# A change to a kernel

A Trainium2 kernel in raw Bass. Each change is traced through the code before it is run; then its result is given, and at the end why.

## The inputs

From the reference program:

~~~python
kernel_name = 'mk_lm_tower_d2_tok_ids4096_r4_b8214f'
~~~

The reference program's inputs, by name, type and shape:

~~~text
x: int32 [2, 1024]
L0_tok_dim_embedding: float32 [50257, 8]
L0_tok_compatibility: float32 [8, 8]
L0_attn_Wq: float32 [1024, 1024]
L0_attn_Wk: float32 [1024, 256]
L0_attn_Wv: float32 [1024, 256]
L0_attn_Wo: float32 [1024, 1024]
L0_ffn_W_base: float32 [1024, 1024]
L0_ffn_b_base: float32 [1024]
L0_ffn_W_router: float32 [8, 1024]
L0_ffn_A: float32 [8, 16, 1024]
L0_ffn_B: float32 [8, 1024, 16]
L1_attn_Wq: float32 [1024, 1024]
L1_attn_Wk: float32 [256, 1024]
L1_attn_Wv: float32 [256, 1024]
L1_attn_Wo: float32 [1024, 1024]
L1_ffn_A: float32 [8, 16, 1024]
L1_ffn_B: float32 [8, 1024, 16]
L1_ffn_Wr: float32 [8, 1024]
L1_ffn_br: float32 [8]
~~~

## The kernel

This version passes the check below. Parts that the changes do not touch are left out, as marked.

~~~python
from contextlib import ExitStack
from itertools import count
import concourse.bass as bass
from concourse import mybir
ALU = mybir.AluOpType
ACT = mybir.ActivationFunctionType
AX_X = mybir.AxisListType.X
F32 = mybir.dt.float32
BF16 = mybir.dt.bfloat16
I32 = mybir.dt.int32
U32 = mybir.dt.uint32
ds = bass.ds
P = 128
B = 2
T = 1024
D = 1024
NT = B * T // P
TT = T // P
KD = D // P
H = 32
HKV = 8
G = H // HKV
DH = D // H
HALF = DH // 2
# ... lines 25 to 33 stand in the diff
R = 16
ER = NE * R
# ... lines 36 to 39 left out
AIM = KEEP - 3.5
MASKED = -1e18
TAKEN = -3e38
SEG = TT * (TT + 1) // 2 * P
NS = 2 * (TT - 1)
# ... lines 45 to 53 left out
def chunks(n, size=BANK):
    return [(a, min(size, n - a)) for a in range(0, n, size)]
def over_tiles(eng, step, peeled=1):
# ... lines 57 to 65 left out
    for _ in range(steps):
# ... lines 67 to 87 left out
        self.ident, self.bias, self.rope, self.arrived, self.LOADED = ident, bias, rope, arrived, loaded
# ... lines 89 to 92 left out
def token_map(nc, ids, embedding, compat, const, h_dram, w, w_in, w_dram, same, next_h, next_h_in):
    with ExitStack() as ctx:
        sb = lambda n, s, d=F32: ctx.enter_context(nc.sbuf_tensor(n, s, d))
        ps = lambda n, s: ctx.enter_context(nc.psum_tensor(n, s, F32))
        sem = lambda n: ctx.enter_context(nc.semaphore(n))
        idx = sb("tok_idx", [P, NT], I32)
        rows = sb("tok_rows", [P, NT, C])
# ... lines 100 to 103 left out
        ident, same_in = same.ident, same.arrived
# ... lines 105 to 109 left out
        ps_t = ps_h.rearrange("p a c -> p (a c)")[:, 4 * BANK:8 * BANK]
        GROUPS = P // DH
        ids_in, const_in, rows_in = sem("t_ids_in"), sem("t_const_in"), sem("t_rows_in")
        shifted, exped, prob_ready = sem("t_shifted"), sem("t_exped"), sem("t_prob_ready")
# ... lines 114 to 116 left out
        with nc.Block() as block:
            @block.gpsimd
            def _(pool):
                pool.dma_start(idx[:, :], ids).then_inc(ids_in, 16)
                pool.wait_ge(ids_in, 16)
                for j in range(NT):
                    nc.gpsimd.indirect_dma_start(
                        out=rows[:, j, :], out_offset=None, in_=embedding,
                        in_offset=bass.IndirectOffsetOnAxis(ap=idx[:, j:j + 1].bitcast(U32), axis=0),
                    ).then_inc(rows_in, 16)
            @block.sync
            def _(sp):
                same.load(sp, const)
                sp.wait_ge(cleared, 1)
                for r in range(GROUPS):
                    sp.dma_start(cmat[:, r * DH:r * DH + C], compat).then_inc(const_in, 16)
                for k in range(KD):
                    sp.dma_start(w[:, k, :], w_dram[k * P:(k + 1) * P, :]).then_inc(w_in[k], 16)
                for j in range(NT):
                    sp.wait_ge(h_ready, j + 1)
                    sp.dma_start(h_dram[j * P:(j + 1) * P, :], hout[:, j % 4, :]).then_inc(stored[j % 4], 16)
                    if j in (NT - 4, NT - 3):
                        k = j - (NT - 4)
                        sp.wait_ge(stored[k], 16)
                        sp.dma_start(next_h[:, k, :], h_dram[k * P:(k + 1) * P, :]).then_inc(next_h_in[k], 16)
                for k in range(4):
                    sp.wait_ge(stored[k], 16 * (NT // 4))
            @block.vector
            def _(dve):
# ... lines 146 to 170 left out
            def _(pe):
                pe.wait_ge(same_in, same.LOADED)
                pe.wait_ge(const_in, 16 * GROUPS)
                pe.wait_ge(prob_ready, 1)
# ... lines 175 to 183 left out
                for j in range(0, NT, 2):
                    if j >= 4:
                        pe.wait_ge(h_ready, j - 2)
                    for r in range(GROUPS):
                        t, a = j + r // 2, r % 2 * BANK
                        s0 = (t // TT) * T + a
                        m = nc.tensor.matmul(ps_h[:, t % 4, a:a + BANK], pcT[r * DH:r * DH + C, t * P:(t + 1) * P],
                                             pT[r * DH:r * DH + C, s0:s0 + BANK], start=True, stop=True,
                                             tile_position=(r * DH, 0))
# ... lines 193 to 195 left out
            def _(act):
                act.wait_ge(shifted, 1)
                nc.scalar.activation(rows[:, :, :], prob[:, :, :], ACT.Exp).then_inc(exped, 1)
                for j in range(NT):
                    act.wait_ge(map_done, j + 1)
                    if j >= 4:
                        act.wait_ge(stored[j % 4], 16 * (j // 4))
                    nc.scalar.activation(hout[:, j % 4, :], ps_h[:, j % 4, :], ACT.Tanh,
                                         scale=0.5).then_inc(h_ready, 1)
NUMBERS = count()
def wait_alone(eng, sem, value, met, met_value):
    if isinstance(value, int):
        eng.wait_ge(sem, value)
        return
    with eng.register(f"target_{next(NUMBERS)}") as target:
        eng.reg_mov(target, value)
        eng.wait_ge(met, met_value)
        eng.wait_ge(sem, target)
def project(nc, tag, w_in, use, same, h_dram, qk_dram, v_dram, w, h, h_in, rot, hn, ahead):
    with ExitStack() as ctx:
        sb = lambda n, s, d=F32: ctx.enter_context(nc.sbuf_tensor(tag + n, s, d))
        ps = lambda n, s: ctx.enter_context(nc.psum_tensor(tag + n, s, F32))
        sem = lambda n: ctx.enter_context(nc.semaphore(tag + n))
        ident, rope, const_in = same.ident, same.rope, same.arrived
# ... lines 220 to 237 stand in the diff
        v_rows = v_dram.rearrange("p (g c) -> p g c", g=HKV)
        with nc.Block() as block:
            @block.sync
            def _(sp):
                def load(j, par):
                    wait_alone(sp, hn_ready, j + 1, const_in, same.LOADED)
                    h_at = j * P + 2 * P
                    sp.dma_start(h[:, par, :], h_dram[ds(h_at, P), :]).then_inc(h_in[par], 16)
                def store_v(j, par):
                    wait_alone(sp, v_ready, j + 1, const_in, same.LOADED)
                    v_at = j * DH
                    sp.dma_start(v_rows[:, :, ds(v_at, DH)],
                                 v[:, par, :].rearrange("p (g c) -> p g c", g=HKV)).then_inc(v_out[par], 16)
                def store_qk(j, par):
# ... lines 252 to 258 stand in the diff
                    if not (isinstance(j, int) and j == 0):
                        store_qk(j - 1, 1 - par)
                step(0, 0)
# ... lines 262 to 265 left out
                for x in (*qk_out, *v_out):
                    sp.wait_ge(x, 16 * (TT // 2))
# ... lines 268 to 275 left out
            def _(pe):
# ... lines 277 to 283 left out
                def qkv(j, par, n):
                    if n == 0:
                        pe.wait_ge(hT_ready, j + 1)
                    if not (isinstance(j, int) and j == 0):
                        pe.wait_ge(rope_done, j * 3 + (n - 2))
                        if n == 2:
                            pe.wait_ge(v_ready, j)
                    for k in range(KD):
                        if isinstance(j, int) and j == 0 and n == 0:
                            pe.wait_ge(w_in[k], 16 * use)
                        m = nc.tensor.matmul(ps_qkv[:, n * BANK:(n + 1) * BANK], hT[:, par, k * P:(k + 1) * P],
# ... lines 295 to 309 stand in the diff
                    qkv(j, par, 1)
                    if not last:
                        row_transposes(j + 1, 1 - par)
                    qkv(j, par, 2)
# ... lines 314 to 320 stand in the diff
            @block.scalar
            def _(act):
                def row_evac(j, par):
                    act.wait_ge(hT_done, j + 1)
                    if not (isinstance(j, int) and j < 2):
                        act.wait_ge(qkv_done, j * 3 - 3)
                    for a, n in chunks(D):
                        m = nc.scalar.copy(hT[:, par, a:a + n], ps_h[:, a:a + n])
                    m.then_inc(hT_ready, 1)
# ... lines 330 to 336 stand in the diff
                    if not first:
                        if not (isinstance(j, int) and j < 3):
                            stored(j - 1, 1 - par, qk_out)
                        qk_evac(j - 1, 1 - par)
                def stored(j, par, sems):
                    act.wait_ge(sems[par], (j - par) * 8)
                row_evac(0, 0)
                step(0, 0, True, False)
                step(1, 1, False, False)
                step(2, 0, False, False)
                with act.Fori(0, (NT - 4) // 2) as r:
                    for c in (3, 4):
                        step(r * 2 + c, c % 2, False, False)
# ... lines 350 to 377 stand in the diff
                    if isinstance(j, int):
                        dve.wait_ge(h_in[par], 16 * (j // 2 + 1))
# ... lines 380 to 385 left out
                def rotate(j, par, n):
                    heads = (BANK if n < 2 else QK - 2 * BANK) // DH
# ... lines 388 to 394 stand in the diff
                    pos = (j % TT) * (2 * DH)
                    which = n // 2
# ... lines 397 to 402 left out
                    nc.vector.tensor_tensor(rot[:, par, a:e], rot[:, par, a:e], half[:, n, 0:e - a],
                                            ALU.add).then_inc(rope_done, 1)
                def step(j, par, first, last):
                    if not last:
                        norm(j + 1, 1 - par)
                    for n in range(3):
                        rotate(j, par, n)
                    if not (isinstance(j, int) and j < 2):
# ... lines 411 to 417 stand in the diff
                step(2, 0, False, False)
                with dve.Fori(0, (NT - 4) // 2) as r:
# ... lines 420 to 422 left out
def load_queries_keys(sp, gi, q, k, qk_dram, arrived, wait=None):
    g, b = gi % HKV, gi // HKV
# ... lines 425 to 436 stand in the diff
    if wait is not None:
        wait()
    sp.dma_start(v, v_dram[:, ds(v_at, TT * DH)]).then_inc(arrived, 16)
def store_strips(sp, gi, y, o, o_dram, done, wait):
    g, b = gi % HKV, gi // HKV
    wait()
    for m in range(2):
        c_at, t_at = g * P + (2 * y + m) * DH, b * T
        sp.dma_start(o_dram[ds(c_at, DH), ds(t_at, T)].rearrange("d (h c) -> h d c", h=2),
                     o[2 * m * DH:(2 * m + 2) * DH, :]).then_inc(done, 16)
def store_turned(sp, gi, o, o_dram, done, wait):
    g, b = gi % HKV, gi // HKV
    c_at, t_at = g * P, b * T
    wait()
    sp.dma_start(o_dram[ds(c_at, P), ds(t_at, T)], o).then_inc(done, 16)
def wait_met(eng, sem, value):
    if not (isinstance(value, int) and value <= 0):
        eng.wait_ge(sem, value)
def attention(nc, same, q, k, v, group_in, qk_dram, v_dram, o_dram, ahead):
    GROUPS = B * HKV
    LOOPS = GROUPS // 2
    PAIRED = ((7, 0), (6, 1), (5, 2), (4, 3))
    UPG = len(PAIRED)
    UNITS = 2 * UPG
    SPU = 2 * G
    STEPS = UNITS * SPU
    WIDE = TT + 1
# ... lines 464 to 470 stand in the diff
            for i in PAIRED[u % UPG]:
                for m in range(G):
# ... lines 473 to 477 left out
    with ExitStack() as ctx:
        sb = lambda n, s, d=F32: ctx.enter_context(nc.sbuf_tensor("a0_" + n, s, d))
        ps = lambda n, s: ctx.enter_context(nc.psum_tensor("a0_" + n, s, F32))
        sem = lambda n: ctx.enter_context(nc.semaphore("a0_" + n))
        ident, bias_f, const_in = same.ident, same.bias, same.arrived
        ident_b, bias_b = sb("ident_b", [P, P], BF16), sb("bias_b", [P, P], BF16)
        x_neg = sb("x_neg", [P, 4, T])
        prob = sb("prob", [P, 2, T])
        probT = sb("probT", [P, 2, G, WIDE * P])
        shift = sb("shift", [P, 4])
        total, inv = sb("total", [P, 2, SPU]), sb("inv", [P, 2, SPU])
# ... lines 489 to 495 stand in the diff
        inv_ready, wide_ready, pv_done = sem("inv_ready"), sem("wide_ready"), sem("pv_done")
        invT_ready, o_ready = sem("invT_ready"), sem("o_ready")
# ... lines 498 to 505 left out
        with nc.Block() as block:
            @block.sync
            def _(sp):
                ahead(sp)
                def store(gi, x, it):
                    store_turned(sp, gi, o[:, x, :], o_dram, o_out[x],
                                 lambda: wait_alone(sp, o_ready, it * UNITS + (x + 1) * UPG, const_in, same.LOADED))
# ... lines 513 to 519 stand in the diff
                    store(GROUPS - 2 + x, x, LOOPS - 1)
                for x in range(2):
                    sp.wait_ge(o_out[x], 16 * LOOPS)
            @block.tensor
            def _(pe):
                pe.wait_ge(const_ready, 1)
                def body(at, first, last):
                    def scores(s):
                        u, i, m, mine = PLAN[s % STEPS]
# ... lines 529 to 542 stand in the diff
                        else:
                            wait_met(pe, probT_dve, at(CHUNKS // 2, n // 2 + 1))
                    def turn(s):
                        u, i, m, mine = PLAN[s]
                        pe.wait_ge(exp_done, at(STEPS, s + 1))
# ... lines 548 to 553 left out
                    def values(u):
# ... lines 555 to 568 left out
                        for j in range(2):
                            mm = nc.tensor.transpose(ps_o[:, u % 2, (2 + j) * P:(3 + j) * P],
                                                     inv_wide[:, u % 2, j * P:(j + 1) * P], ident[:, :])
# ... lines 572 to 583 stand in the diff
                        values(UNITS - 1)
                over_pairs(pe, body)
            @block.gpsimd
            def _(pool):
                def body(at, first, last):
                    for u in range(UNITS):
                        wait_alone(pool, inv_ready, at(UNITS, u + 1), const_in, same.LOADED)
                        nc.gpsimd.tensor_copy(inv_wide[:, u % 2, :].rearrange("p (s c) -> p s c", c=DH),
                                              inv[:, u % 2, :].unsqueeze(2).to_broadcast([P, SPU, DH])).then_inc(wide_ready, 1)
                over_pairs(pool, body)
            @block.scalar
            def _(act):
                def body(at, first, last):
                    def exps(s):
                        u, i, m, mine = PLAN[s % STEPS]
                        act.wait_ge(shift_ready, at(STEPS, s + 1))
# ... lines 600 to 608 left out
                    def evac(s):
                        u, i, m, mine = PLAN[s]
                        for n, a, w in mine:
                            if n % 2 == 0:
# ... lines 613 to 615 left out
                                nc.scalar.copy(probT[:, u % 2, m, c:c + w * P],
                                               ps_t[:, n % 2, 0:w * P]).then_inc(probT_act, 1)
                    def inverse_evac(u):
                        act.wait_ge(pv_done, at(UNITS, u + 1))
                        nc.scalar.copy(invT[:, u % 2, :], ps_o[:, u % 2, 2 * P:4 * P]).then_inc(invT_ready, 1)
# ... lines 621 to 632 left out
            def _(dve):
                dve.wait_ge(const_in, same.LOADED)
                nc.vector.tensor_copy(ident_b[:, :], ident[:, :])
                nc.vector.tensor_copy(bias_b[:, :], bias_f[:, :]).then_inc(const_ready, 1)
                def body(at, first, last):
                    def fetch(s):
                        u, i, m, mine = PLAN[s % STEPS]
# ... lines 640 to 646 stand in the diff
                        for n, a, w in mine:
                            if n % 2 == 1:
# ... lines 649 to 651 left out
                                nc.vector.tensor_copy(probT[:, u % 2, m, c:c + w * P],
                                                      ps_t[:, n % 2, 0:w * P]).then_inc(probT_dve, 1)
                    def invert(u):
                        dve.wait_ge(exp_done, at(STEPS, (u + 1) * SPU))
# ... lines 656 to 679 left out
def kept_attention(nc, same, tables, const_in, q, k, v, qk_in, v_in, prob, qk_dram, v_dram, o_dram, meanwhile):
    PAIRS = B * H // 2
    PPG = G // 2
    TILES = [(m, i) for m in range(2) for i in range(TT)]
    RANKED = [(m, i) for m, i in TILES if i]
# ... lines 685 to 690 stand in the diff
        sb = lambda n, s, d=F32: ctx.enter_context(nc.sbuf_tensor("a1_" + n, s, d))
        ps = lambda n, s: ctx.enter_context(nc.psum_tensor("a1_" + n, s, F32))
        sem = lambda n: ctx.enter_context(nc.semaphore("a1_" + n))
        ident, bias_f = same.ident, same.bias
        ident_b, bias_b = sb("ident_b", [P, P], BF16), sb("bias_b", [P, P], BF16)
# ... lines 696 to 699 left out
        sign, last = sb("sign", [P, SEG + P], FP8), sb("last", [P, 2 * SEG], FP8)
# ... lines 701 to 714 left out
        limit, follow = sb("limit", [P, NS]), sb("follow", [P, NS])
        fail, marked = sb("fail", [P, NS]), sb("marked", [P, NS])
# ... lines 717 to 723 stand in the diff
        exp_done, prob_ready = sem("exp_done"), sem("prob_ready")
# ... lines 725 to 727 left out
        def ps_seg(m, i):
            return m * SEG + off(i)
# ... lines 730 to 741 left out
        def share(seq, part, parts):
            return seq[len(seq) * part // parts:len(seq) * (part + 1) // parts]
        with nc.Block() as block:
# ... lines 745 to 751 stand in the diff
                        load_next(g + 1)
                    for y in range(PPG):
                        store_strips(sp, g, y, o[:, :], o_dram, o_out,
                                     lambda: wait_alone(sp, o_ready, g * PPG + (y + 1), const_in, 48))
                        if not more and y == 0:
                            meanwhile(sp)
                    wait_alone(sp, o_out, g * 64 + 64, const_in, 48)
                    if more:
                        load_values(sp, g + 1, v[:, :], v_dram, v_in)
                load_next(0)
                with sp.Fori(0, B * HKV - 2) as g:
                    group(g, True, True)
                group(B * HKV - 2, False, True)
                group(B * HKV - 1, False, False)
            @block.tensor
# ... lines 767 to 786 stand in the diff
                        for c in range(0, w, P):
                            at = ps_seg(m, i) + a + c
# ... lines 789 to 797 left out
                    def values(n):
                        pe.wait_ge(probT_ready, (s - 2) * TURNED + (n + 3))
                        _, _, i, a, w = CH[n]
# ... lines 801 to 807 left out
                    if st["value"]:
                        if par == 0:
                            pe.wait_ge(v_in, (s - 2) * 8 + 16)
                        pe.wait_ge(prob_ready, (s - 2) * NS + NS)
# ... lines 812 to 814 left out
                        for n in range(0, NC, 2):
                            turn(*CH[n])
                            turn(*CH[n + 1])
                            if n:
# ... lines 819 to 826 stand in the diff
                def slot(s, par, st):
                    def evac(n, m, i, a, w):
                        act.wait_ge(turn_done, (s - 2) * TURNED + (n + 2))
                        nc.scalar.copy(probT[:, n % 4, 0:w], ps_t[:, (n + 1) % 3, 0:w]).then_inc(probT_ready, 1)
                    def inverse_evac():
                        act.wait_ge(turn_done, (s - 2) * TURNED + 1)
                        nc.scalar.copy(invT[:, :], ps_t[:, 0, :]).then_inc(probT_ready, 1)
# ... lines 834 to 845 left out
                    def count(p):
                        if p == 0:
                            act.drain()
                        wait_alone(act, t_ready, s * PASSES + (p + 1), const_in, 48)
# ... lines 850 to 887 left out
            def _(dve):
# ... lines 889 to 903 left out
                def slot(s, par, st):
# ... lines 905 to 1051 left out
                    def keep(r):
                        m, i = RANKED[r]
                        n = TILES.index((m, i))
                        at, w = ps_seg(m, i), (i + 1) * P
                        return nc.vector.scalar_tensor_tensor(out=prob[:, y, at:at + w], in0=x[:, y, at:at + w],
# ... lines 1057 to 1067 stand in the diff
                        dve.wait_ge(probT_ready, (s - 2) * TURNED + 1)
                        if not (isinstance(s, int) and s == 2):
                            dve.wait_ge(o_out, (s - 2) * 32)
                        nc.vector.tensor_tensor(o[:, :], ps_o[:, :], invT[:, :], ALU.mult).then_inc(o_ready, 1)
# ... lines 1072 to 1078 left out
                    def exact_where_needed():
                        dve.reg_load(which, failing[:, :])
                        with dve.If_ne(which, 0):
# ... lines 1082 to 1085 left out
                            for n in range(NS):
                                dve.reg_alu(this, which, 1 << n, ALU.bitwise_and)
                                with dve.If_ne(this, 0):
                                    select_exactly(n)
                                    if n in KEEPS[2]:
                                        keep(n)
                                dve.nop()
# ... lines 1093 to 1101 stand in the diff
                        if st["keep"]:
                            if p == 0:
                                wait_alone(dve, signs_done, s * PASSES, const_in, 48)
# ... lines 1105 to 1107 left out
                            if p == 2:
                                any_failing()
                                dve.wait_ge(exp_done, (s - 1) * (2 * TT) + 2 * TT)
                        keeps, fetches = KEEPS[p] if st["keep"] else (), FETCHES[p] if st["score"] else ()
                        gathers = GATHERS[p] if st["score"] else ()
                        if p == 2:
                            for r in keeps:
                                keep(r).then_inc(prob_ready, 1)
# ... lines 1116 to 1118 left out
                            for n in fetches:
                                fetch(n)
# ... lines 1121 to 1140 stand in the diff
                        part(p)
                        if st["search"] and p < PASSES - 1:
# ... lines 1143 to 1146 left out
def mixture(nc, tag, w_in, use, wo, base, bT, bias, base_in, rest_in, ar_dram, const, same, h_dram, o_dram, out_dram, turned, ahead, behind):
    top2 = True
    AR = ER + NE
    with ExitStack() as ctx:
        sb = lambda n, s, d=F32: ctx.enter_context(nc.sbuf_tensor(tag + n, s, d))
        ps = lambda n, s: ctx.enter_context(nc.psum_tensor(tag + n, s, F32))
        sem = lambda n: ctx.enter_context(nc.semaphore(tag + n))
        ident, const_in = same.ident, same.arrived
# ... lines 1155 to 1165 left out
        expd, best, at, at_f = sb("expd", [P, NE]), sb("best", [P, 8]), sb("at", [P, 8], U32), sb("at_f", [P, 2])
        part = sb("part", [P, 2])
        ps_wo, ps_y, ps_t = ps("ps_wo", [P, D]), ps("ps_y", [P, D]), ps("ps_t", [P, D])
# ... lines 1169 to 1175 left out
        with nc.Block() as block:
            @block.sync
            def _(sp):
                def load_o(at, par):
                    if turned:
                        sp.dma_start(o[:, par, :].rearrange("p (k c) -> p k c", c=P),
                                     o_rows[:, :, ds(at, P)]).then_inc(o_in[par], 16)
                    else:
                        sp.dma_start(o[:, par, :], o_dram[ds(at, P), :]).then_inc(o_in[par], 16)
# ... lines 1185 to 1194 left out
                def step(j, par):
                    next_at, at = j * P + 2 * P, j * P
                    if turned:
                        wait_alone(sp, wo_done, j * 2 + 2, const_in, same.LOADED)
                    else:
                        wait_alone(sp, oT_done, j + 1, const_in, same.LOADED)
                    load_o(next_at, par)
                    store(j, par, at)
                    sp.dma_start(h[:, par, :], h_dram[ds(next_at, P), :]).then_inc(h_in[par], 16)
# ... lines 1204 to 1214 left out
            def _(pe):
# ... lines 1216 to 1270 left out
                def step(j, par, first, last):
                    if not first:
                        low_transpose(j - 1)
                    if not last and not turned:
                        out_transposes(j + 1, 1 - par)
                    if not first:
                        up(j - 1, 1 - par)
                    if not last:
                        out_project(j + 1, 1 - par)
                    down(j, par)
                    if top2:
                        if first:
                            pe.wait_ge(base_in, 16)
                        dense(j, par)
                    if not last:
                        row_transposes(j + 1, 1 - par)
# ... lines 1287 to 1313 left out
                def step(j, par, first, last):
                    if not first:
                        low_evac(j - 1)
                    if not last and not turned:
                        out_evac(j + 1)
                    act.wait_ge(neg_ready, j + 1)
                    nc.scalar.activation(expd[:, :], logit[:, :], ACT.Exp, bias=neg[:, :],
                                         accum_out=total[:, :]).then_inc(exp_done, 1)
                    if not last:
                        row_evac(j + 1)
# ... lines 1324 to 1392 left out
                def step(j, par, first, last):
                    if not first:
                        finish(j - 1, 1 - par)
                    if not last:
                        residual(j + 1, 1 - par)
                    route(j, par)
# ... lines 1399 to 1402 left out
def last_mixture(nc, tag, w_in, use, wo, same, ar_dram, b_dram, bias_dram, const, h_dram, o_dram, out_dram, turned):
    AR = ER + NE
    RING = 4
    with ExitStack() as ctx:
        sb = lambda n, s, d=F32: ctx.enter_context(nc.sbuf_tensor(tag + n, s, d))
        ps = lambda n, s: ctx.enter_context(nc.psum_tensor(tag + n, s, F32))
        sem = lambda n: ctx.enter_context(nc.semaphore(tag + n))
        ident, const_in = same.ident, same.arrived
# ... lines 1411 to 1418 left out
        ps_wo, ps_y, ps_t = ps("ps_wo", [P, D]), ps("ps_y", [P, D]), ps("ps_t", [P, D])
# ... lines 1420 to 1428 left out
        with nc.Block() as block:
# ... lines 1430 to 1566 left out
            def _(dve):
# ... lines 1568 to 1609 left out
def constants():
# ... lines 1611 to 1622 left out
    share = np.clip(1 - AIM / keys, 0.02, 0.98)
    low, high = np.full(share.shape, -4.0), np.full(share.shape, 4.0)
    for _ in range(40):
# ... lines 1626 to 1636 left out
    return {"ident": np.eye(P, dtype=np.float32), "rope": np.ascontiguousarray(rope), "causal": causal,
            "search": np.ascontiguousarray(search), "bits": np.ascontiguousarray(bits), "iota": np.ascontiguousarray(iota)}
# ... lines 1639 to 1646 stand in the diff
        same_in, search_in = sem("same_in"), sem("search_in")
        h0_in, h1_in = [sem("h0_in0"), sem("h0_in1")], [sem("h1_in0"), sem("h1_in1")]
        group_in, qk_in, v_in = [sem("group_in0"), sem("group_in1")], sem("qk_in"), sem("v_in")
        base_in, rest_in = sem("base_in"), sem("rest_in")
        sb = lambda c, n, s, d=F32: c.enter_context(nc.sbuf_tensor(n, s, d))
# ... lines 1652 to 1659 left out
        rot = arena[:, free:free + 2 * QK].rearrange("p (y c) -> p y c", y=2)
        rows = arena[:, free + 2 * QK:free + 2 * (QK + D)].rearrange("p (y c) -> p y c", y=2)
        ident, causal = sb(ctx, "ident", [P, P]), sb(ctx, "causal", [P, P])
        def load_weights(sp, w, dram):
            for k in range(KD):
# ... lines 1665 to 1677 stand in the diff
            def second_group_and_weights(sp):
                load_group(sp, 1)
                load_weights(sp, wo0, t["wo0"])
                sp.dma_start(base, t["base"].rearrange("(k p) n -> p k n", p=P)).then_inc(base_in, 16)
# ... lines 1682 to 1688 stand in the diff
            same1 = Same(ident, causal, sb(now, "rope1", [P, 2, TT * 2 * DH]), same_in, 64)
            wqkv1 = sb(now, "wqkv1", [P, KD, QKV])
# ... lines 1691 to 1699 left out
                    sp.dma_start(h1_rows[:, j, :], h1[j * P:(j + 1) * P, :]).then_inc(h1_in[j], 16)
# ... lines 1701 to 1707 stand in the diff
                       lambda sp: load_weights(sp, wo1, t["wo1"]))
        last_mixture(nc, "m1_", w_in, 4, wo1, same, t["ar1"], t["b1"], t["router_bias"], const, h1, o1, out, True)
# ... lines 1710 to 1742 left out
~~~

## The check

Each version is built for the chip and then run in the instruction-level simulator with its race detector on. The run must end, and the outputs must be finite and agree with the reference within bounds. A version can fail by a data race, a semaphore race, a deadlock, NaN or inf, wrong values, a read of memory that it has not written, or a refusal by the build. The simulator fills memory that was never written with NaN and refuses most reads of bytes that still belong to an earlier tile. The race detector takes semaphore waits and drains, with what follows from them, as order. Queue order serves between TensorE's matmuls and transposes, except in the row-tile case below; on another engine it does not order a compute instruction's write after an earlier compute instruction's read, whatever the distance. It also counts as data races, when nothing orders them, two engines on one PSUM bank and 32-partition quadrant, reads included; two matmuls from different row tiles of one tiling mode into one bank and quadrant; and two Pool instructions in which different Q7 cores both read or both write the same 16 partitions, the cores being counted from each operand's start partition. A wait on an engine's compute instruction covers its earlier compute instructions. Most reads of SBUF or PSUM bytes last written under another tensor's name are refused, padding included.

## Change 1, to the kernel above

~~~diff
--- before.py
+++ after.py
@@ -25,9 +25,7 @@
 QK = (H + HKV) * DH
 QKV = QK + HKV * DH
 NQK = QK // P
-SPLITS = 3
-Q_PARTS = ((0, 0, 0, 1), (1, 2, 1, 2))
-K_PARTS = ((0, 1, 2, 0), (1, 0, 2, 1))
+STRIPS = P // DH
 BANK = 512
 C = 8
 NE = 8
@@ -220,18 +218,15 @@
         hT = sb("hT", [P, 2, KD * P])
         half = sb("half", [P, 3, BANK])
         v = sb("v", [P, 2, HKV * DH])
-        part = sb("part", [P, 2, SPLITS * QK], BF16)
-        qkT = sb("qkT", [P, 2, SPLITS * QK], BF16)
-        ident_b = sb("ident_b", [P, P], BF16)
+        qkT = sb("qkT", [P, 2, QK])
         stats, mv, rstd = sb("stats", [P, 2, 12]), sb("mv", [P, 2, 2]), sb("rstd", [P, 2, 4])
         ps_qkv = ps("ps_qkv", [P, 3 * BANK])
         ps_h = ps("ps_h", [P, 2 * BANK])
-        ps_qk = ctx.enter_context(nc.psum_tensor(tag + "ps_qk", [P, 3, 2 * BANK], BF16))
+        ps_qk = ps("ps_qk", [P, 3, BANK])
         hn_ready, hT_done, hT_ready = sem("hn_ready"), sem("hT_done"), sem("hT_ready")
         qkv_done, rope_done, v_ready = sem("qkv_done"), sem("rope_done"), sem("v_ready")
         qkT_done, qkT_ready = sem("qkT_done"), sem("qkT_ready")
-        parts_ready, const_ready = sem("parts_ready"), sem("const_ready")
-        TURNS = chunks(SPLITS * QK, 2 * BANK)
+        TURNS = chunks(QK)
         NQ = len(TURNS)
         qk_out, v_out = [sem("qk_out0"), sem("qk_out1")], [sem("v_out0"), sem("v_out1")]
         qk_rows = qk_dram.rearrange("(k p) c -> p k c", p=P)
@@ -252,7 +247,7 @@
                     wait_alone(sp, qkT_ready, j * NQ + NQ, const_in, same.LOADED)
                     qk_at = j * P
                     sp.dma_start(qk_rows[:, :, ds(qk_at, P)],
-                                 qkT[:, par, :].rearrange("p (k c) -> p k c", k=SPLITS * NQK)).then_inc(qk_out[par], 16)
+                                 qkT[:, par, :].rearrange("p (k c) -> p k c", k=NQK)).then_inc(qk_out[par], 16)
                 def step(j, par):
                     load(j, par)
                     store_v(j, par)
@@ -295,15 +290,12 @@
                                              w[:, k, n * BANK:(n + 1) * BANK], start=(k == 0), stop=(k == KD - 1))
                     m.then_inc(qkv_done, 1)
                 def qk_transposes(j, par):
-                    pe.wait_ge(parts_ready, j + 1)
                     if not (isinstance(j, int) and j == 0):
                         pe.wait_ge(qkT_ready, j * NQ)
                     for t, (a, n) in enumerate(TURNS):
-                        if t >= 3:
-                            pe.wait_ge(qkT_ready, j * NQ + (t - 2))
+                        pe.wait_ge(rope_done, j * 3 + (t + 1))
                         for c in range(0, n, P):
-                            m = nc.tensor.transpose(ps_qk[:, t % 3, c:c + P], part[:, par, a + c:a + c + P],
-                                                    ident_b[:, :])
+                            m = nc.tensor.transpose(ps_qk[:, t, c:c + P], rot[:, par, a + c:a + c + P], ident[:, :])
                         m.then_inc(qkT_done, 1)
                 def step(j, par, first, last):
                     qkv(j, par, 0)
@@ -314,7 +306,6 @@
                     if not first:
                         qk_transposes(j - 1, 1 - par)
                 pe.wait_ge(const_in, same.LOADED)
-                pe.wait_ge(const_ready, 1)
                 row_transposes(0, 0)
                 over_tiles(pe, step)
                 qk_transposes(NT - 1, (NT - 1) % 2)
@@ -330,7 +321,7 @@
                 def qk_evac(j, par):
                     for t, (a, n) in enumerate(TURNS):
                         act.wait_ge(qkT_done, j * NQ + (t + 1))
-                        nc.scalar.copy(qkT[:, par, a:a + n], ps_qk[:, t % 3, 0:n]).then_inc(qkT_ready, 1)
+                        nc.scalar.copy(qkT[:, par, a:a + n], ps_qk[:, t, 0:n]).then_inc(qkT_ready, 1)
                 def step(j, par, first, last):
                     if not last:
                         row_evac(j + 1, 1 - par)
@@ -350,28 +341,6 @@
                 step(NT - 1, (NT - 1) % 2, False, True)
                 stored(NT - 1, (NT - 1) % 2, qk_out)
                 qk_evac(NT - 1, (NT - 1) % 2)
-            @block.gpsimd
-            def _(pool):
-                def step(j, par, first, last):
-                    x = rot[:, par, :]
-                    hi, mid, lo = (part[:, par, k * QK:(k + 1) * QK] for k in range(SPLITS))
-                    if not (isinstance(j, int) and j < 2):
-                        pool.wait_ge(qkT_done, j * NQ - NQ)
-                    wait_alone(pool, rope_done, j * 3 + 3, const_in, same.LOADED)
-                    nc.gpsimd.tensor_copy(hi, x)
-                    pool.drain()
-                    nc.gpsimd.tensor_tensor(x, x, hi, ALU.subtract)
-                    pool.drain()
-                    nc.gpsimd.tensor_copy(mid, x)
-                    pool.drain()
-                    nc.gpsimd.tensor_tensor(lo, x, mid, ALU.subtract).then_inc(parts_ready, 1)
-                step(0, 0, True, False)
-                step(1, 1, False, False)
-                with pool.Fori(0, (NT - 4) // 2) as r:
-                    for c in (2, 3):
-                        step(r * 2 + c, c % 2, False, False)
-                step(NT - 2, 0, False, False)
-                step(NT - 1, 1, False, True)
             @block.vector
             def _(dve):
                 def norm(j, par):
@@ -388,7 +357,7 @@
                     a, e = n * BANK, n * BANK + heads * DH
                     dve.wait_ge(qkv_done, j * 3 + n + 1)
                     if n == 0 and not (isinstance(j, int) and j < 2):
-                        dve.wait_ge(parts_ready, j - 1)
+                        dve.wait_ge(qkT_done, (j - 1) * NQ)
                     x = ps_qkv[:, a:e].rearrange("p (h c) -> p h c", c=DH)
                     y = rot[:, par, a:e].rearrange("p (h c) -> p h c", c=DH)
                     z = half[:, n, 0:e - a].rearrange("p (h c) -> p h c", c=DH)
@@ -411,7 +380,6 @@
                         dve.wait_ge(v_out[par], (j - par) * 8)
                     nc.vector.tensor_copy(v[:, par, :], ps_qkv[:, QK:QKV]).then_inc(v_ready, 1)
                 dve.wait_ge(const_in, same.LOADED)
-                nc.vector.tensor_copy(ident_b[:, :], ident[:, :]).then_inc(const_ready, 1)
                 norm(0, 0)
                 step(0, 0, True, False)
                 step(1, 1, False, False)
@@ -425,12 +393,26 @@
     q_at, k_at, t_at = g * P, g * DH + H * DH, b * T
     if wait is not None:
         wait()
-    for x in range(2):
-        for r in range(4):
-            rows = slice(r * DH, (r + 1) * DH)
-            sp.dma_start(q[rows, x, :, :], qk_dram[ds(q_at + Q_PARTS[x][r] * QK, P), ds(t_at, T)].rearrange(
-                "(m d) t -> d m t", d=DH)).then_inc(arrived, 16)
-            sp.dma_start(k[rows, x, :], qk_dram[ds(k_at + K_PARTS[x][r] * QK, DH), ds(t_at, T)]).then_inc(arrived, 16)
+    heads = qk_dram[ds(q_at, P), ds(t_at, T)].rearrange("(y m d) t -> m d y t", m=2, d=DH)
+    for r in range(STRIPS):
+        rows = slice(r * DH, (r + 1) * DH)
+        sp.dma_start(q[rows, :, :], heads[r // 2]).then_inc(arrived, 16)
+        sp.dma_start(k[rows, :], qk_dram[ds(k_at, DH), ds(t_at, T)]).then_inc(arrived, 16)
+def pair_scores(nc, ps, q, k, i, ident_b, bias_b):
+    half = (i + 1) * P // 2
+    for r in range(STRIPS):
+        rows, m, a = slice(r * DH, (r + 1) * DH), r // 2, r % 2
+        nc.tensor.matmul(ps[:, m, a, 0:half], q[rows, i * P:(i + 1) * P], k[rows, a * half:(a + 1) * half], start=True,
+                         stop=False, tile_position=(r * DH, 0), skip_group_check=True)
+    done = []
+    for m in range(2):
+        for a in range(2) if i == 0 else (1,):
+            c, w = (0, half) if i == 0 else (half - P, P)
+            at = a * half if i == 0 else 0
+            last = nc.tensor.matmul(ps[:, m, a, c:c + w], ident_b[:, :], bias_b[:, at:at + w], start=False, stop=True,
+                                    skip_group_check=True)
+        done.append(last)
+    return done
 def load_values(sp, gi, v, v_dram, arrived, wait=None):
     g, b = gi % HKV, gi // HKV
     v_at = g * (NT * DH) + b * (TT * DH)
@@ -464,7 +446,7 @@
     SHARES = {i: [(0, i + 1)] if i < 4 else [(0, (i + 1) // 2), ((i + 1) // 2, i + 1 - (i + 1) // 2)] for i in range(TT)}
     CPU = sum(G * len(SHARES[i]) for i in PAIRED[0])
     CHUNKS = UNITS * CPU
-    LOADED = 16 * 17
+    LOADED = 16 * 9
     def plan():
         n, steps = 0, []
         for u in range(UNITS):
@@ -489,7 +471,7 @@
         inv_wide = sb("inv_wide", [P, 2, SPU * DH])
         invT = sb("invT", [P, 2, 2 * P])
         o = sb("o", [P, 2, T])
-        ps_s, ps_t, ps_o = ps("ps_s", [P, 2, 2 * BANK]), ps("ps_t", [P, 2, BANK]), ps("ps_o", [P, 2, BANK])
+        ps_s, ps_t, ps_o = ps("ps_s", [P, 2, 2, BANK]), ps("ps_t", [P, 2, BANK]), ps("ps_o", [P, 2, BANK])
         const_ready = sem("const_ready")
         s_done, shift_ready, exp_done, t_done = sem("s_done"), sem("shift_ready"), sem("exp_done"), sem("t_done")
         probT_act, probT_dve = sem("probT_act"), sem("probT_dve")
@@ -513,7 +495,7 @@
                 with sp.Fori(0, LOOPS - 1) as it:
                     for x in range(2):
                         store(it * 2 + x, x, it)
-                        load_queries_keys(sp, it * 2 + (2 + x), q[:, x, :, :, :], k[:, x, :, :], qk_dram, group_in[x],
+                        load_queries_keys(sp, it * 2 + (2 + x), q[:, x, :, :], k[:, x, :], qk_dram, group_in[x],
                                           lambda: wait_alone(sp, o_out[x], it * 16 + 16, const_in, same.LOADED))
                         load_values(sp, it * 2 + (2 + x), v[:, x, :], v_dram, group_in[x])
                 for x in range(2):
@@ -529,14 +511,9 @@
                         x = u // UPG
                         if s % (STEPS // 2) == 0:
                             pe.wait_ge(group_in[x], at(LOADED, (s // STEPS + 1) * LOADED))
-                        wait_met(pe, shift_ready, at(STEPS, s - 1))
-                        for a, w in chunks((i + 1) * P):
-                            for y in range(2):
-                                nc.tensor.matmul(ps_s[:, s % 2, a:a + w], q[:, x, y, m, i * P:(i + 1) * P],
-                                                 k[:, x, y, a:a + w], start=(y == 0), stop=False,
-                                                 skip_group_check=True)
-                        nc.tensor.matmul(ps_s[:, s % 2, i * P:(i + 1) * P], ident_b[:, :], bias_b[:, :], start=False,
-                                         stop=True, skip_group_check=True).then_inc(s_done, 1)
+                        wait_met(pe, shift_ready, at(STEPS, s))
+                        for done in pair_scores(nc, ps_s, q[:, x, m // 2, :], k[:, x, :], i, ident_b, bias_b):
+                            done.then_inc(s_done, 1)
                     def evacuated(n):
                         if n % 2 == 0:
                             wait_met(pe, probT_act, at(CHUNKS // 2, n // 2 + 1))
@@ -572,12 +549,10 @@
                         mm.then_inc(pv_done, 1)
                     if first:
                         scores(0)
-                        scores(1)
-                        scores(2)
                     for s in range(STEPS):
+                        if s % 2 == 0 and (s + 2 < STEPS or not last):
+                            scores(s + 2)
                         turn(s)
-                        if s + 3 < STEPS or not last:
-                            scores(s + 3)
                         if s % SPU == 1 and not (first and s < SPU):
                             values(s // SPU - 1)
                     if last:
@@ -640,7 +615,7 @@
                         dve.wait_ge(s_done, at(STEPS, s + 1))
                         wait_met(dve, exp_done, at(STEPS, s - 3))
                         c, w = s % 4, (i + 1) * P
-                        nc.vector.tensor_scalar(x_neg[:, c, 0:w], ps_s[:, s % 2, 0:w], -1.0, None, ALU.mult, ALU.min,
+                        nc.vector.tensor_scalar(x_neg[:, c, 0:w].rearrange("p (a c) -> p a c", a=2), ps_s[:, s % 2, :, 0:w // 2], -1.0, None, ALU.mult, ALU.min,
                                                 accum_out=shift[:, c:c + 1]).then_inc(shift_ready, 1)
                     def evac(s):
                         u, i, m, mine = PLAN[s]
@@ -685,6 +660,8 @@
     CH = [(n, m, i, a, w) for n, (m, i, a, w) in enumerate(
         (m, i, a, w) for i in range(TT) for a, w in chunks((i + 1) * P) for m in range(2))]
     NC = len(CH)
+    PAIRED = [(m, i) for i in range(TT) for m in range(2)]
+    RANKED_PAIRED = [RANKED.index(t) for t in PAIRED if t[1]]
     SHORT = [n for n, (m, i) in enumerate(RANKED) if i == 1]
     SHORT_W = 2 * P
     with ExitStack() as ctx:
@@ -717,7 +694,7 @@
         code, codeT = sb("code", [P, 32]), sb("codeT", [P, 32])
         codes, failing = sb("codes", [1, P], I32), sb("failing", [1, 1], I32)
         best, floor, everything = sb("best", [P, 8]), sb("floor", [P, 1]), sb("everything", [P, 1])
-        ps_s, ps_t, ps_o = ps("ps_s", [P, 2, 2 * BANK]), ps("ps_t", [P, 3, BANK]), ps("ps_o", [P, BANK])
+        ps_s, ps_t, ps_o = ps("ps_s", [P, 2, 2, BANK]), ps("ps_t", [P, 3, BANK]), ps("ps_o", [P, BANK])
         const_ready, o_out = sem("const_ready"), sem("o_out")
         s_done, x_ready = sem("s_done"), sem("x_ready")
         t_ready, signs_done = sem("t_ready"), sem("signs_done")
@@ -745,7 +722,7 @@
             @block.sync
             def _(sp):
                 def load_next(g):
-                    load_queries_keys(sp, g + 1, q[:, :, :, :], k[:, :, :], qk_dram, qk_in,
+                    load_queries_keys(sp, g + 1, q[:, :, :], k[:, :], qk_dram, qk_in,
                                       lambda: wait_alone(sp, s_done, g * (4 * TT) + 4 * TT, const_in, 48))
                 def group(g, ahead, more):
                     if ahead:
@@ -767,20 +744,13 @@
             def _(pe):
                 pe.wait_ge(const_ready, 1)
                 def slot(s, par, st):
-                    def scores(n):
-                        m, i = TILES[n]
-                        if n == 0 and (1 - par) == 0:
-                            pe.wait_ge(qk_in, (s + 1) * 128 + 256)
-                        if not (isinstance(s, int) and s < 0 and n < 2):
-                            pe.wait_ge(x_ready, (s + 1) * (2 * TT) + (n - 1))
-                        head = ((1 - par) * 2) + m
-                        for a, w in chunks((i + 1) * P):
-                            for y in range(2):
-                                nc.tensor.matmul(ps_s[:, n % 2, a:a + w], q[:, y, head, i * P:(i + 1) * P],
-                                                 k[:, y, a:a + w], start=(y == 0), stop=False,
-                                                 skip_group_check=True)
-                        nc.tensor.matmul(ps_s[:, n % 2, i * P:(i + 1) * P], ident_b[:, :], bias_b[:, :], start=False,
-                                         stop=True, skip_group_check=True).then_inc(s_done, 1)
+                    def scores(i):
+                        if i == 0 and (1 - par) == 0:
+                            pe.wait_ge(qk_in, (s + 1) * 64 + 128)
+                        if not (isinstance(s, int) and s < 0 and i == 0):
+                            pe.wait_ge(x_ready, (s + 1) * (2 * TT) + 2 * i)
+                        for done in pair_scores(nc, ps_s, q[:, 1 - par, :], k, i, ident_b, bias_b):
+                            done.then_inc(s_done, 1)
                     def turn(n, m, i, a, w):
                         if n >= 2:
                             pe.wait_ge(probT_ready, (s - 2) * TURNED + (n - 1))
@@ -819,8 +789,8 @@
                                 values(n - 2)
                         values(NC - 2)
                     if st["score"]:
-                        for n in range(2 * TT):
-                            scores(n)
+                        for i in range(TT):
+                            scores(i)
                 over_slots(pe, slot)
             @block.scalar
             def _(act):
@@ -1057,11 +1027,12 @@
                                                               scalar=limit[:, r:r + 1], in1=prob[:, y, at:at + w],
                                                               op0=ALU.is_ge, op1=ALU.mult,
                                                               accum_out=total[:, y, n:n + 1])
-                    def fetch(n):
-                        m, i = TILES[n]
-                        at, w = ps_seg(m, i), (i + 1) * P
-                        dve.wait_ge(s_done, (s + 1) * (2 * TT) + (n + 1))
-                        nc.vector.tensor_scalar(x[:, y, at:at + w], ps_s[:, n % 2, 0:w], 1.0, None, ALU.mult, ALU.max,
+                    def fetch(k):
+                        m, i = PAIRED[k]
+                        n, at, w = TILES.index((m, i)), ps_seg(m, i), (i + 1) * P
+                        dve.wait_ge(s_done, (s + 1) * (2 * TT) + (k + 1))
+                        nc.vector.tensor_scalar(x[:, y, at:at + w].rearrange("p (a c) -> p a c", a=2),
+                                                ps_s[:, m, :, 0:w // 2], 1.0, None, ALU.mult, ALU.max,
                                                 accum_out=top[:, y, n:n + 1]).then_inc(x_ready, 1)
                     def normalise():
                         dve.wait_ge(pv_done, (s - 2) * (NC // 2) + NC // 2)
@@ -1093,9 +1064,9 @@
                         dve.nop()
                         dve.drain()
                     RANKS = [range(0, TT), range(TT, NS), (), (), ()]
-                    KEEPS = [(), (), range(0, TT - 1), range(TT - 1, NS - 2), range(NS - 2, NS)]
-                    FETCHES = [(), (), range(0, 4), range(4, 12), range(12, 2 * TT)]
-                    GATHERS = [(), (), (), range(0, 3), range(3, NS - 4)]
+                    KEEPS = [(), (), RANKED_PAIRED[:8], RANKED_PAIRED[8:12], RANKED_PAIRED[12:]]
+                    FETCHES = [(), (), range(0, 6), range(6, 12), range(12, 2 * TT)]
+                    GATHERS = [(), (), (), RANKED_PAIRED[:8], RANKED_PAIRED[8:]]
                     def part(p):
                         if st["search"]:
                             count_short(p)
@@ -1121,20 +1092,26 @@
                             if st["value"]:
                                 normalise()
                         elif p > 2:
-                            for k in range(max(len(keeps), len(fetches))):
-                                if k == len(keeps):
+                            for r in keeps[:2]:
+                                keep(r).then_inc(prob_ready, 1)
+                            keeps, gathers = keeps[2:], gathers if p == 3 else gathers[:2]
+                            dve.drain()
+                            for k in range(0, max(len(keeps), len(fetches)), 2):
+                                for n in fetches[k:k + 2]:
+                                    fetch(n)
+                                for r in keeps[k:k + 2]:
+                                    keep(r).then_inc(prob_ready, 1)
+                                if k >= len(keeps):
                                     dve.drain()
-                                for r in keeps[k:k + 1]:
-                                    keep(r).then_inc(prob_ready, 1)
-                                for n in fetches[k:k + 1]:
-                                    fetch(n)
-                                for n in share(gathers, k, 4) if k < 4 else ():
+                                for n in share(gathers, k // 2, len(fetches) // 2) if fetches else ():
                                     gather(n, y)
+                                if k < len(keeps):
+                                    dve.drain()
                         if p == 4 and st["keep"]:
                             invert()
                         if p == 4 and st["score"]:
                             dve.drain()
-                            for n in range(NS - 4, NS):
+                            for n in RANKED_PAIRED[-4:]:
                                 gather(n, y)
                             start(y)
                     for p in range(PASSES):
@@ -1639,8 +1616,8 @@
 def build(nc, t, out, const):
     dram = lambda n, s, d=F32: nc.dram_tensor(n, s, d, kind="Internal").ap()
     h0, h1 = dram("h0", (B * T, D)), dram("h1", (B * T, D))
-    qk0, v0, o0 = dram("qk0", (SPLITS * QK, B * T), BF16), dram("v0", (P, HKV * NT * DH)), dram("o0", (D, B * T))
-    qk1, v1, o1 = dram("qk1", (SPLITS * QK, B * T), BF16), dram("v1", (P, HKV * NT * DH)), dram("o1", (D, B * T))
+    qk0, v0, o0 = dram("qk0", (QK, B * T)), dram("v0", (P, HKV * NT * DH)), dram("o0", (D, B * T))
+    qk1, v1, o1 = dram("qk1", (QK, B * T)), dram("v1", (P, HKV * NT * DH)), dram("o1", (D, B * T))
     with ExitStack() as ctx:
         sem = lambda n: ctx.enter_context(nc.semaphore(n))
         w_in = [sem(f"w_in{k}") for k in range(KD)]
@@ -1665,13 +1642,13 @@
                 sp.dma_start(w[:, k, :], dram[k * P:(k + 1) * P, :]).then_inc(w_in[k], 16)
         with ExitStack() as now:
             same = Same(ident, causal, sb(now, "rope0", [P, 2, TT * 2 * DH]), same_in, 48)
-            q0, k0 = sb(now, "q0", [P, 2, 2, G, T], BF16), sb(now, "k0", [P, 2, 2, T], BF16)
+            q0, k0 = sb(now, "q0", [P, 2, G // 2, T]), sb(now, "k0", [P, 2, T])
             vals0 = sb(now, "vals0", [P, 2, TT * DH])
             with nc.sbuf_tensor("h0_rows", [P, 2, D], F32) as h0_rows:
                 token_map(nc, t["ids"], t["embedding"], t["compat"], const, h0, wqkv0, w_in, t["wqkv0"], same, h0_rows,
                           h0_in)
                 def load_group(sp, x):
-                    load_queries_keys(sp, x, q0[:, x, :, :, :], k0[:, x, :, :], qk0, group_in[x])
+                    load_queries_keys(sp, x, q0[:, x, :, :], k0[:, x, :], qk0, group_in[x])
                     load_values(sp, x, vals0[:, x, :], v0, group_in[x])
                 project(nc, "p0_", w_in, 1, same, h0, qk0, v0, wqkv0, h0_rows, h0_in, rot, rows,
                         lambda sp: load_group(sp, 0))
@@ -1682,7 +1659,7 @@
                 sp.dma_start(b0, t["b0"]).then_inc(rest_in, 16)
                 sp.dma_start(base_bias, t["base_bias"].partition_broadcast(P)).then_inc(rest_in, 16)
             attention(nc, same, q0, k0, vals0, group_in, qk0, v0, o0, second_group_and_weights)
-        q1, k1 = sb(ctx, "q1", [P, 2, G, T], BF16), sb(ctx, "k1", [P, 2, T], BF16)
+        q1, k1 = sb(ctx, "q1", [P, G // 2, T]), sb(ctx, "k1", [P, T])
         vals1 = sb(ctx, "vals1", [P, TT * DH])
         tables = sb(ctx, "search", [P, 3, NS]), sb(ctx, "iota", [P, 8]), sb(ctx, "bits", [P, NS])
         with ExitStack() as now:
@@ -1701,7 +1678,7 @@
             mixture(nc, "m0_", w_in, 2, wo0, base, b0, base_bias, base_in, rest_in, t["ar0"], const, same, h0, o0, h1,
                     True, projection_weights, first_rows)
             def first_group(sp):
-                load_queries_keys(sp, 0, q1[:, :, :, :], k1[:, :, :], qk1, qk_in)
+                load_queries_keys(sp, 0, q1[:, :, :], k1[:, :], qk1, qk_in)
                 load_values(sp, 0, vals1[:, :], v1, v_in)
             project(nc, "p1_", w_in, 3, same1, h1, qk1, v1, wqkv1, h1_rows, h1_in, rot, rows, first_group)
         kept_attention(nc, same, tables, search_in, q1, k1, vals1, qk_in, v_in, prob, qk1, v1, o1,
~~~

### Trace

1. The hunks in diff order.
- Constants: `SPLITS`, `Q_PARTS`, `K_PARTS` go; `STRIPS = 4` comes.
- `project`: `part`, `ident_b`, `parts_ready`, `const_ready` go. `qkT` becomes fp32 `[P, 2, QK]` and `ps_qk` fp32 `[P, 3, BANK]`. `TURNS` becomes `chunks(1280)`. PE transposes `rot` directly, the Pool block goes, and `rotate` waits on `qkT_done`.
- `load_queries_keys`: 8 DMAs instead of 16. `pair_scores` is new.
- `attention`: `LOADED`, the `ps_s` shape, `scores` by pairs, and the fetch operand change.
- `kept_attention`: `PAIRED` order, waits on `qk_in` and `x_ready`, the fetch/keep/gather schedule.
- `build`: fp32 `qk0`, `qk1`, `q0`, `k0`, `q1`, `k1`.

2. Space. `q0` goes from 32 KiB to 2·2·1024·4 = 16 KiB; `k0` stays at 8 KiB; `q1` goes from 16 to 8 KiB and `k1` stays at 4 KiB. `qkT` falls from 15360 to 10240 bytes. SBUF shrinks. PSUM in `project` is 3+2+3 = 8 banks, in `attention` 4+2+2 = 8, in `kept_attention` 4+3+1 = 8. All fit.

3. `project`, transposes. QK = 40·32 = 1280, so `TURNS` is (0,512), (512,512), (1024,256) and NQ = 3. Turn t reads the columns that `rotate(j, par, t)` wrote, under `rope_done >= j*3+(t+1)`. Each rotate's final add increments once, so j=0 gives 1, 2, 3 and j=15 gives 46, 47, 48. Bank t is rewritten only after `qkT_ready >= j*NQ`, that is, after every evacuation of tile j-1. Input, identity and output are all fp32. ACT reads bank t while PE writes bank t+1, so no collision.

4. Does `rotate` overwrite `rot` too early? Tile j writes parity j%2, last read by `qk_transposes(j-2)`. The wait `qkT_done >= (j-1)*NQ` is 3 at j=2 and 42 at j=15, exactly tiles 0..j-2. Removing Pool also removes its in-place writes of `rot`. All users of `parts_ready` and of `const_ready` inside `project` are gone with their signals.

5. Cycle in `project`? DVE step j needs `transposes(j-2)`, the tail of PE step j-1. That tail needs `rope_done` of j-2 and ACT's evacuation of j-3. ACT step j-2 does that evacuation after `row_evac(j-1)`, which needs PE's row transposes in step j-2. Every edge points backwards. The store has 10 row blocks on both sides, so its shape agrees.

6. Loading. `"(y m d) t -> m d y t"` indexed by `r // 2` is [32, 2, 1024], matching `q[rows, :, :]`. Strip r holds heads 2y + r//2; each strip holds the same key head. There are 8 DMAs plus one for values, so 16·9 fits `LOADED`. In the kept layer 128 per group fits `(s+1)*64+128`: s=-1 gives 128, s=1 gives 256. Each strip is fully written before use.

7. `pair_scores`. Strip r targets bank (r//2, r%2), so four row tiles write four banks, and successive pairs reuse each bank with the same row tile. The width is 64(i+1) ≤ 512. For i=0 the bias covers 64 columns in each half at offset a·64. For i=7, half=512 and bias columns 384..511 of half 1 are keys 896..1023, the diagonal block. For i=1, c=0 covers keys 128..255. Each strip matmul has `start=True` over all four quadrants, so the Trainium skill's PSUM page has the bits set over its columns and the bias adds.

8. Is the full-array bias matmul a row-tile conflict with strips 1 and 3? The check names different row tiles of one tiling mode. The bias uses all 128 rows, another mode, so that clause does not apply, and the Trainium skill's TensorE page has matmuls start and complete in program order. Some doubt remains over how the detector treats a change of mode. The increment sits on the last bias of each m, after all four strips, so it covers both banks.

9. `attention`. `scores(s)` waits `shift_ready >= s`: all earlier fetches, hence both pairs of banks are free. `fetch(s)` waits `s_done >= s+1` and reads banks (s%2, 0..1). For even s, PE may still be adding bias at m=1, in other banks. G=4 makes consecutive even/odd steps share i, and `q[:, x, m // 2, :]` picks y.

10. Does pairing lock up? Before `turn(s)` with s even, PE now needs `fetch(s+1)`, which needs exp s-3. Before any `turn(s)` the scores issued reach at least s+2, as the old order did. `scores(64)` at s=62 needs group 0 reloaded, which hangs on unit 3's output, long finished. `scores(32)` at s=30 needs unit 7 of the previous pass, finished by `values` at s=1. The DVE loop order is left out, but a fetch run one ahead of `evac(s)` suffices and the old schedule's three leading scores suggest at least that.

11. Fetch operands. The DVE input is `[P, 2, w/2]` over two banks, one PSUM input only; the output is the matching split of a contiguous fp32 run. The halves join in key order. The accumulator still covers all w elements.

12. Kept layer, PE. `x_ready >= (s+1)*16+2i` means both tiles of row i-1 are fetched. `fetch(k)` takes (m,i) = (k%2, k//2) with `s_done` k+1, matching the emission order; it reads `ps_s[:, m]`. `load_next` waits 32 per group: two pairs of 16. `q[:, 1 - par, :]` equals the old head pair.

13. Fetch overwrites `x[:, y]` where keep read it; does a drain always stand between? Position p in `RANKED_PAIRED` is k=p+2. Pass 2 keeps k=2..9 and fetches 0..5; the lines between are left out, but the old pass 2 had the same overlap (ranks 0..2 with tiles 1..3). Pass 3 keeps 10, 11, drains, fetches 6, 7, keeps 12, 13, drains, fetches 8, 9, drains, fetches 10, 11. Pass 4 keeps 14, 15, drains, fetches 12, 13, drains, fetches 14, 15. Each keep is drained before its tile is overwritten.

14. Gathers need fetched, drained tiles. Pass 3 shares 8 positions in 3: positions 0–1 (k 2,3), 2–4 (k 4..6), 5–7 (k 7..9). Tiles 6, 7 are drained before the second share and 8, 9 before the third. Pass 4 takes positions 8, 9 (k 10, 11), fetched in pass 3; the tail takes the last four after a drain. All 14 occur once. Without `keep`, k ≥ 0 drains each time; without `score`, `if fetches` gives no gather and no division by zero. The body of `gather` is left out.

15. Keeps total 8+4+2 = 14 = NS, so `prob_ready` still reaches its targets, and only the full count is waited for in the printed lines. `n in KEEPS[2]` works on a list and names just the ranks already kept. `invert` follows the drain after the last keeps.

16. Weighing: no fault follows from the printed lines. The riskiest new access is the strip write of `ps_s` for row i over banks DVE has just read, closed by `pe.wait_ge(x_ready, (s + 1) * (2 * TT) + 2 * i)`; beside it, fetch over `x` after keep is closed by `dve.drain()`. What remains is the mode change in one bank and the unseen `gather` and ACT lines. A pass is forecast.

Verdict before the run: it passes the check (chance of passing: 82 in 100).

### Result

The version passed the check. It also gave the right result on a Trainium2 chip.

## Why change 1 passed

A near version deadlocked:

~~~text
DeadlockException: Deadlock detected!
simulate(): machine quiescent with 17 timeline(s) still parked — deadlock:
  core 0 I-11654: parked on SemWait { wait: SyncWait { sync_type: semaphore, id: 203, ant_name: Some("a1_prob_ready"), wait_mode: sem_ge_imm, wait_value: Some(448), wait_reg: None }, receive_overhead_ns: 12 }
  core 0 I-13058: parked on SemWait { wait: SyncWait { sync_type: semaphore, id: 204, ant_name: Some("a1_turn_done"), wait_mode: sem_ge_imm, wait_value: Some(776), wait_reg: None }, receive_overhead_ns: 8 }
[cut]
~~~

From that version to this one:

~~~diff
--- before.py
+++ after.py
@@ -1097,5 +1097,5 @@
                             keeps, gathers = keeps[2:], gathers if p == 3 else gathers[:2]
                             dve.drain()
-                            for k in range(0, len(fetches), 2):
+                            for k in range(0, max(len(keeps), len(fetches)), 2):
                                 for n in fetches[k:k + 2]:
                                     fetch(n)
@@ -1104,5 +1104,5 @@
                                 if k >= len(keeps):
                                     dve.drain()
-                                for n in share(gathers, k // 2, len(fetches) // 2):
+                                for n in share(gathers, k // 2, len(fetches) // 2) if fetches else ():
                                     gather(n, y)
                                 if k < len(keeps):
~~~

The easiest place to break was the slots that keep but score nothing, at the end of `kept_attention`. There `fetches` is `()`, while pass 3 has four keeps. `keeps[:2]` issues two; the other two depend on the loop. `range(0, max(len(keeps), len(fetches)), 2)` still gives one trip, so all 8 + 4 + 2 = 14 keeps increment `prob_ready`. `if fetches else ()` avoids `share` dividing by zero on that trip.

The near version loops over `range(0, len(fetches), 2)`, which is empty there, so each such slot loses two increments. PE waits `prob_ready >= (s - 2) * NS + NS`. With NS = 14 and 32 pairs, the last target is 32·14 = 448, the parked value, and it cannot be reached. The other park, `a1_turn_done` at 776, is likely ACT's `inverse_evac` of the same last slot: 31·25 + 1, if the unprinted `TURNED` is 25. PE has not reached that slot's turns. The earlier target, 434, can be passed because later keeps top up the same cumulative count. That explains why the park is at the end.

The deciding rule comes from the code: a final cumulative wait whose target is the total needs every increment in every kind of slot. The message confirms it.

The trace in hindsight. The forecast was right. Step 15 was the deciding one: its total of 14 recounts correctly and `prob_ready` does reach 448. But it added up the `KEEPS` lists without running a keep-only slot; step 14 named the missing `score` only for gathers and the division, and neither step quoted `max(len(keeps), len(fetches))`, the line the near version shows to be decisive. Step 10 rested on the left-out DVE order, steps 13 and 14 on left-out pass 2 and `gather` lines. The simulator pass settles, for the checker, step 8's doubt about full-array and row-tile matmuls in one bank; the chip run gave right results as well.

To carry over. When a change interleaves two work lists in one loop, run it for the first and last slots, where either list is empty, and recount the semaphore increments against the final cumulative wait.
